# A change to a kernel

A Trainium2 kernel in raw Bass. Each change is traced through the code before it is run; then its result is given, and at the end why.

## The inputs

The reference program's inputs, by name, type and shape:

~~~text
x: float32 [32, 56, 128]
ctx_1024: float32 [32, 1500, 128]
L0_attn_Wq: float32 [128, 128]
L0_attn_Wkv: float32 [64, 128]
L0_attn_Wproj: float32 [128, 128]
L0_xattn_Wqkv: float32 [384, 128]
L0_xattn_Wout: float32 [128, 128]
L0_xattn_b_out: float32 [128]
L0_xattn_Wgate: float32 [128, 128]
L0_xattn_b_gate: float32 [128]
L0_xattn_gamma: float32 [128]
L0_xattn_beta: float32 [128]
L0_ffn_w_router: float32 [128, 8]
L0_ffn_b_router: float32 [8]
L0_ffn_w1: float32 [8, 128, 512]
L0_ffn_b1: float32 [8, 512]
L0_ffn_w2: float32 [8, 512, 128]
L0_ffn_b2: float32 [8, 128]
~~~

## The kernel

This version passes the check below. Parts that the changes do not touch are left out, as marked.

~~~python
from contextlib import ExitStack
import numpy as np
import concourse.bass as bass
from concourse import mybir
F32 = mybir.dt.float32
F32R = mybir.dt.float32r
U32 = mybir.dt.uint32
BF16 = mybir.dt.bfloat16
I32 = mybir.dt.int32
ALU = mybir.AluOpType
ACT = mybir.ActivationFunctionType
AX = mybir.AxisListType
B, T, D = 32, 56, 128
S = 1500
NH, HD = 16, 8
NKV = 4
N = B * T
TP = 2 * T
NT = N // TP
CH = 125
NC = S // CH
KB = 500
NB = S // KB
HQ = NH * T
NP = B // 2
HALF = HQ // 2
GH = 4
NG = NH // GH
GC = GH * T
VH = 2
NMX = HQ // 128
E, F, TOPK = 8, 512, 2
CAP = max(1, int(1.25 * N / E))
SLOTS = E * CAP
NQ = SLOTS // TP
FAR = 2 * SLOTS
PART = 64
NOWHERE = 4 * N
WHOLE = 1.5 * 2 ** 23
FT = F // 128
EPS_LN = 1e-5
EPS_NORM = 1e-6
VW = HD + 1
VROW = NH * VW + 14
NGRP = 4
BARRED = 1024
VAR_STEPS = 4
RSTD_STEPS = 5
BIAS_LEN = 128
HAT = 13
QC = 3
CQ = NC // QC
BQ = NC // 4
W_COLS = [("qk", D + NKV * HD), ("v", NKV * HD), ("proj", D), ("xq", D), ("xqp", D), ("xk", D),
          ("xv", D), ("out", D), ("gate", D), ("gamma", 1), ("beta", 1), ("b_out", D), ("b_gate", D),
          ("router", E), ("b_router", E)]
C_COLS = [("ident", 128), ("causal", T), ("mask8", NH // 2), ("mask16", NH), ("mask4", GH), ("cosq", T), ("sinq", T),
          ("cosa", HD), ("sina", HD), ("before", TP), ("ones", TP), ("iota", E), ("slot", E),
          ("edge", NQ + 1), ("within", TP), ("high", TOPK * NT), ("low", TOPK * NT)]
def columns(cols):
    at, out = 0, {}
    for name, n in cols:
        out[name] = (at, at + n)
        at += n
    return out, at
W_AT, W_N = columns(W_COLS)
C_AT, C_N = columns(C_COLS)
def strided(ap, dims, off=0):
    return bass.AP(ap.tensor, ap.offset + off, [list(ap.ap[0])] + [list(d) for d in dims])
def positive(eng, sem, value):
    if not isinstance(value, int) or value > 0:
        eng.wait_ge(sem, value)
class Own:
    def __init__(self, eng, sem):
        self.eng, self.sem, self.n = eng, sem, 0
    def mark(self, ins):
        ins.then_inc(self.sem, 1)
        self.n += 1
    def settle(self):
        self.eng.wait_ge(self.sem, self.n)
    def link(self, ins):
        self.mark(ins)
        self.settle()
class Core:
    def __init__(self, nc, ctx):
        self.nc, self.ctx = nc, ctx
    def sb(self, name, shape, dt=F32):
        return self.ctx.enter_context(self.nc.sbuf_tensor(name, shape, dt))
    def sem(self, name):
        return self.ctx.enter_context(self.nc.semaphore(name))
# ... lines 91 to 109 left out
PIECE = NC // NB
CTX_GOT = 16 * NB
CONTEXT_ARRAYS = ("stats", "apart", "square", "mean", "scaled", "rstd", "shift")
CONTEXT_SIGNALS = ("stats_made", "var_made", "rstd_made", "xn_made")
# ... lines 114 to 139 left out
def normalise_chunk(act, at, n, half, c):
    if c == 0:
        act.wait_ge(at["rstd_made"], RSTD_STEPS * (n + 1))
    x = at["xin"][0:CH, half, c, :]
    act.activation(x, x, ACT.Identity, bias=at["shift"][:, c:c + 1], scale=at["rstd"][:, c:c + 1])\
       .then_inc(at["xn_made"], 1)
def self_attention(nc, psum, wt, ct, x1, xq_split, start, tables, ins):
    x_rows, x_cols, wpack, cpack, ctx_in, rope, hats, nodes = ins
    hat_dram, node_dram = tables
    W = lambda n: wt[:, W_AT[n][0]:W_AT[n][1]]
    C = lambda n: ct[:, C_AT[n][0]:C_AT[n][1]]
    ident = C("ident")
    NQK = D + NKV * HD
    NHK = NH + NKV
    GT = NT // NGRP
    GN = GT * TP
    LANE = NKV * VW
    with ExitStack() as ctx:
# ... lines 158 to 214 left out
        BANKS = ((6, 7), (0, 1), (2, 3), (4, 5))
# ... lines 216 to 219 left out
        def _(sp):
            wide = W_AT["v"][1]
            sp.dma_start(wt[:, 0:wide], wpack[:, 0:wide]).then_inc(got_wq, 16)
            sp.dma_start(ct[:], cpack).then_inc(got_c, 16)
            sp.dma_start(node32[:], nodes).then_inc(table_got, 16)
            sp.dma_start(hat32[:], hats).then_inc(table_got, 16)
            sp.dma_start(wt[:, wide:], wpack[:, wide:]).then_inc(got_w, 16)
            sp.dma_start(xr[:], x_rows.rearrange("(t p) d -> p t d", p=TP)).then_inc(got_r, 16)
            for n in range(2):
                for r in range(NB):
                    piece = slice(PIECE * r, PIECE * (r + 1))
                    sp.dma_start(start["xin"][:, n, piece, :], ctx_in[n, :, piece]).then_inc(start["ctx_got"][n], 16)
            sp.dma_start(start["tab"][:], rope).then_inc(start["tab_got"], 16)
            sp.wait_ge(table_made, 2)
            sp.dma_start(hat_dram, hatr[:].bitcast(F32)).then_inc(table_put, 16)
            sp.dma_start(node_dram, noder[:].bitcast(F32)).then_inc(table_put, 16)
            for g in range(NGRP):
                sp.wait_ge(q_split, g + 1)
                few = slice(2 * GT * g, 2 * GT * (g + 1))
                for c in range(NG):
                    rows = slice(32 * c, 32 * c + 32)
                    for part, src in ((0, q_hi[rows, group(g)]), (1, q_lo[rows, g % 2, :])):
                        sp.dma_start(xq_split[part, few, :, c, :].rearrange("b r t -> r b t"),
                                     src.bitcast(F32).rearrange("r (b t) -> r b t", t=T)).then_inc(q_stored[g % 2], 16)
            for s in q_stored:
                sp.wait_ge(s, 16 * NG * NGRP)
            sp.wait_ge(table_put, 32)
# ... lines 247 to 270 left out
            def scores(n):
                pe.wait_ge(spread, n + 1)
                if n % GT == 0:
                    pe.wait_ge(kT_out, n // GT + 1)
                if n < 2:
                    pe.wait_ge(sq_out, n + 2)
                    pe.wait_ge(v_out, 2 * (n + 2))
                if n == 0:
                    pe.wait_ge(rounded, 1)
                    pe.wait_ge(padded, 1)
                if n >= 2:
                    pe.wait_ge(e_made, n - 1)
                i = n % GT
                for h in range(2):
                    for r in range(2):
                        at = (2 * i + r) * T
                        pe.matmul(psum[64 * r:64 * r + 64, 2 * (n % 2) + h, 0:HALF],
                                  kT[64 * h:64 * h + 64, (n // GT) % 2, at:at + 64],
                                  qbd[64 * h:64 * h + 64, n % 2, r, :, :], start=True, stop=False,
                                  skip_group_check=True)
                for h in range(2):
                    for r in range(2):
                        mm = pe.matmul(psum[64 * r:64 * r + 64, 2 * (n % 2) + h, 0:HALF],
                                       cr[64 * h:64 * h + T, 64 * h:64 * h + 64],
                                       strided(cr[64 * h:64 * h + T, 128:128 + T], [[0, NH // 2], [1, T]]),
                                       start=False, stop=True, skip_group_check=True)
                mm.then_inc(s_made, 1)
# ... lines 298 to 320 left out
            def turn_y(g):
                pe.wait_ge(y_made, 2 * (g + 1))
                for i in range(GT):
                    mm = pe.transpose(psum[:, 6, i * TP:(i + 1) * TP], y[:, g % 2, i, :], ident[0:TP, 0:TP])
                mm.then_inc(yT_made, 1)
            def output(g):
                pe.wait_ge(yT_out, g + 1)
                for i in range(GT):
                    mm = pe.matmul(psum[0:TP, 6, i * D:(i + 1) * D], yT[:, i * TP:(i + 1) * TP], W("proj"),
                                   start=True, stop=True)
                mm.then_inc(pr_made, 1)
            def turn_xn(g):
                pe.wait_ge(xn_made, GT * (g + 1))
                for i in range(GT):
                    mm = pe.transpose(psum[:, 7, i * TP:(i + 1) * TP], xn[:, i, :], ident[0:TP, 0:TP])
                mm.then_inc(xnT_made, 1)
            def queries(g, part):
                pe.wait_ge(xnT_out, g + 1)
                name, bank = (("xq", 7), ("xqp", 6))[part]
                pe.matmul(psum[:, bank, 0:GN], W(name), xnT[:], start=True, stop=True).then_inc(q_made, 1)
# ... lines 341 to 409 left out
            def queries_out(g):
                act.wait_ge(d_made, 2 * g + 1)
                if g >= 2:
                    act.wait_ge(spread, GT * (g - 1))
                act.copy(qT[:, g % 2, :], psum[:, 6, 0:GN]).then_inc(qT_out, 1)
            def exponential(n):
                act.wait_ge(s_made, n + 1)
                if n >= 3:
                    act.wait_ge(o_made, n - 2)
                act.activation(prob[:, n % 3, :].rearrange("p (a c) -> p a c", a=2),
                               psum[:, 2 * (n % 2):2 * (n % 2) + 2, 0:HALF], ACT.Exp,
                               scale=HD ** -0.5).then_inc(e_made, 1)
# ... lines 422 to 428 left out
            def yT_copy(g):
                act.wait_ge(yT_made, g + 1)
                if g:
                    act.wait_ge(pr_made, g)
                act.copy(yT[:], psum[:, 6, 0:GN]).then_inc(yT_out, 1)
# ... lines 434 to 448 left out
            def high_part(g):
                act.wait_ge(q_summed, g + 1)
                act.copy(q_hi[:, group(g)], q_sum[:, g % 2, :]).then_inc(q_rounded, 1)
            def lengths(first, beyond):
                act.wait_ge(nrm_in, beyond)
                act.activation(nrm[:, 1, first:beyond, :], nrm[:, 0, first:beyond, :], ACT.Sqrt).then_inc(nrm_out, 1)
# ... lines 455 to 496 left out
            def turned_part(g):
                dve.wait_ge(qk_out, g + 1)
                if g >= 2:
                    dve.wait_ge(d_made, 2 * (g - 1))
                own.mark(dve.tensor_tensor(heads(t1, g % 2), heads(qk, g),
                                           strided(C("cosa")[0:TP], [[0, GT * NHK], [1, HD]]), ALU.mult))
            def squares(g):
                dve.wait_ge(sq_out, g + 1)
                dve.tensor_reduce(nrm[:, 0, g, :], heads(sq, g), AX.X, ALU.add).then_inc(nrm_in, 1)
            def both_parts(g):
                dve.wait_ge(sin_made, 2 * (g + 1))
                own.settle()
                own.mark(dve.tensor_tensor(flat(t1, g % 2), flat(t1, g % 2), flat(t2, g % 2), ALU.add))
            def inverse(first, beyond):
                dve.wait_ge(nrm_out, 1 if first == 0 else 2)
                own.link(dve.tensor_scalar(nrm[:, 2, first:beyond, :], nrm[:, 1, first:beyond, :], EPS_NORM, None,
                                           ALU.add))
                own.link(dve.reciprocal(nrm[:, 0, first:beyond, :], nrm[:, 2, first:beyond, :]))
            def unit(g):
                own.settle()
                dve.tensor_tensor(heads(t1, g % 2), heads(t1, g % 2), strided(nrm[:, 0, g, :], [[1, GT * NHK], [0, HD]]),
                                  ALU.mult).then_inc(qn_made, 1)
            def keys_out(g):
                dve.wait_ge(d_made, 2 * g + 2)
                if g >= 2:
                    dve.wait_ge(s_made, GT * (g - 1))
                dve.tensor_copy(kT[:, g % 2, 0:GN], psum[:, 7, 0:GN]).then_inc(kT_out, 1)
# ... lines 524 to 567 left out
            def low_part(g):
                dve.wait_ge(q_rounded, g + 1)
                if g >= 2:
                    dve.wait_ge(q_stored[g % 2], 32 * NG)
                dve.tensor_tensor(q_lo[:, g % 2, :], q_sum[:, g % 2, :], q_hi[:, group(g)].bitcast(F32), ALU.subtract)\
                   .then_inc(q_split, 1)
# ... lines 574 to 590 left out
            turned_part(3)
            both_parts(3)
            unit(3)
            normalise(0)
            keys_out(2)
            first_norm(0)
            normalise(1)
            keys_out(3)
            first_norm(1)
            rotate_queries(0)
            low_part(0)
            dve.wait_ge(start["ctx_got"][0], CTX_GOT)
            for c in range(NC):
                dve.bn_stats(start["stats"][:, c, :], start["xin"][0:CH, 0, c, :]).then_inc(start["stats_made"], 1)
            variance(dve, start, 0)
            normalise(2)
            first_norm(2)
            rotate_queries(1)
            low_part(1)
            normalise(3)
            first_norm(3)
            rotate_queries(2)
            low_part(2)
            rotate_queries(3)
            low_part(3)
        @block.gpsimd
        def _(pool):
            pool.memset(start["vx"][:], 1.0)
            for m, value in enumerate((1.0 / D, -0.5)):
                pool.memset(start["whole"][:, m, :], value).then_inc(whole_made, 1)
            for m, value in enumerate((EPS_LN, -0.5)):
                pool.memset(known[:, m, :], value).then_inc(known_made, 1)
            pool.wait_ge(got_c, 16)
            own = Own(pool, own_p)
            def deviations(g):
                var, r, s2 = mv[:, :, 1], dev[:, g % 2, :], second[:, g % 2, :]
                a, b = work[:, 0, :], work[:, 1, :]
                if g == 0:
                    pool.wait_ge(known_made, 2)
                if g >= 2:
                    pool.wait_ge(xn_made, GT * (g - 1))
                pool.wait_ge(var_made, GT * (g + 1))
                own.link(pool.tensor_tensor(a, var, known[:, 0, :], ALU.add))
                pool.tensor_tensor(r, a, known[:, 1, :], ALU.pow).then_inc(dev_made, 1)
                pool.wait_ge(dev_made, g + 1)
                own.link(pool.tensor_tensor(a, var, r, ALU.mult))
                own.link(pool.tensor_tensor(b, a, r, ALU.mult))
                own.link(pool.tensor_tensor(a, b, known[:, 0, :], ALU.add))
                pool.tensor_tensor(s2, a, known[:, 1, :], ALU.pow).then_inc(second_made, 1)
            def swapped(g):
                pool.wait_ge(qk_out, g + 1)
                for a in range(2):
                    lo, hi = 4 * a, 4 - 4 * a
                    pool.tensor_tensor(heads(t2, g % 2)[:, :, lo:lo + 4], heads(qk, g)[:, :, hi:hi + 4],
                                       strided(C("sina")[0:TP], [[0, GT * NHK], [1, 4]], lo), ALU.mult)\
                        .then_inc(sin_made, 1)
            swapped(0)
            swapped(1)
            for n in range(NP):
                g, i = divmod(n, GT)
                if i == 0:
                    pool.wait_ge(qT_out, g + 1)
                if n >= 2:
                    pool.wait_ge(s_made, n - 1)
                at = 2 * i * T
                pool.tensor_tensor(qbd[:, n % 2, :, :, :],
                                   strided(qT[:, g % 2, at:at + TP], [[T, 2], [0, NH // 2], [1, T]]),
                                   strided(C("mask8"), [[0, 2], [1, NH // 2], [0, T]]), ALU.mult).then_inc(spread, 1)
                if n in (1, 3):
                    if n == 3:
                        pool.wait_ge(qn_made, 2)
                    else:
                        pool.wait_ge(qn_made, 1)
                    swapped(2 + n // 2)
                if n in (9, 13):
                    deviations((n - 9) // 4)
            deviations(2)
            deviations(3)
            pool.wait_ge(whole_made, 2)
            inverse_deviation(pool, start, 0)
def cross_attention(nc, psum, wt, ct, xq_split, tables, o_dram, start, ctx_in):
    hat_dram, node_dram = tables
    C = lambda n: ct[:, C_AT[n][0]:C_AT[n][1]]
    ident = C("ident")
    NVG = NH // VH
    OC = VH * T
    with ExitStack() as ctx:
        k = Core(nc, ctx)
        xin, tab, vx, qh, ctx_got, tab_got = (start[n] for n in ("xin", "tab", "vx", "qh", "ctx_got", "tab_got"))
        stats = start["stats"]
        stats_made, rstd_made, xn_made = (start[n] for n in ("stats_made", "rstd_made", "xn_made"))
        W = lambda n: wt[:, W_AT[n][0]:W_AT[n][1]]
        xT = k.sb("b_xT", [128, 2, S])
        kt = k.sb("b_kt", [128, NB, 2, KB])
        khi = k.sb("b_khi", [128, 2, S], F32R)
        klo = k.sb("b_klo", [128, 2, S], F32R)
        stack = k.sb("b_stack", [128, 2, NG, S], F32R)
        qs = k.sb("b_qs", [96, 2, NG, T])
        qstack = k.sb("b_qstack", [97 + 2 * HAT, 2, QC, NG, GC], F32R)
        qmax = k.sb("b_qmax", [128, 2, NH, T], F32R)
        prob = k.sb("b_prob", [CH, 4, HQ])
        mx = k.sb("b_mx", [128, NMX, NB])
        mx1 = k.sb("b_mx1", [128, NMX])
        mneg = k.sb("b_mneg", [NMX, 128], F32R)
        o_sb = k.sb("b_o", [128, 2 * VH, 2, T])
        q_got = [k.sem("b_q_even"), k.sem("b_q_odd")]
        stack_got = [k.sem("b_stack_even"), k.sem("b_stack_odd")]
        m_got = [k.sem("b_m_even"), k.sem("b_m_odd")]
        o_put = k.sem("b_o_put")
        bias_got = [[k.sem(f"b_bias_{b}_{j}") for j in range(QC)] for b in ("even", "odd")]
        hat_put = k.sem("b_hat_put")
        xT_made, xT_out, k_made, k_rot, k_crossed, k_turned, k_sum, k_hi, k_split = (
            k.sem("b_xT_made"), k.sem("b_xT_out"), k.sem("b_k_made"), k.sem("b_k_rot"), k.sem("b_k_crossed"),
            k.sem("b_k_turned"), k.sem("b_k_sum"), k.sem("b_k_hi"), k.sem("b_k_split"))
        v_made, v_out = k.sem("b_v_made"), k.sem("b_v_out")
        qm_made, qk_made = k.sem("b_qm_made"), k.sem("b_qk_made")
        g_made, g_red, g_max, gT_made, m_made = (k.sem("b_g_made"), k.sem("b_g_red"), k.sem("b_g_max"),
                                                 k.sem("b_gT_made"), k.sem("b_m_made"))
        s_made, e_made, pv_made, o_out = k.sem("b_s_made"), k.sem("b_e_made"), k.sem("b_pv_made"), k.sem("b_o_out")
        block = ctx.enter_context(nc.Block())
        BV, BX, BK = 4, 5, 6
        NU = NB * NMX
        UNIT_AT = 5
        UNITS = (1, 2, 2, 2) * NB
        assert sum(UNITS) == NU
        VALUES_AT = (3, 5, 7)
        FIRST, LAST = 2, 27
        def periods(eng, period):
            for p in range(-4, FIRST):
                period(0, p)
            with eng.Fori(FIRST // 2, (LAST + 1) // 2) as i:
                period(i, 0)
                period(i, 1)
            for p in range(LAST + 1, B):
                period(0, p)
        def live(i, n):
            return not isinstance(i, int) or 0 <= n < B
        def later(i, n):
            return live(i, n) and (not isinstance(i, int) or n > 0)
        def seq(i, n):
            return 2 * i + n
        def pair(i, n):
            return i + n // 2
        def units(p, c):
            n, at = (p + 2, c - UNIT_AT) if c >= UNIT_AT else (p + 1, c + NC - UNIT_AT)
            return n, range(sum(UNITS[:at]), sum(UNITS[:at + 1]))
        @block.sync
        def _(sp):
            def bias(n, c):
                row = 32 * (c // BQ)
                sp.dma_start(qstack[97:97 + 2 * HAT, n % 2, c % QC, :, :].rearrange("p g c -> p (g c)").bitcast(F32),
                             node_dram[row:row + 2 * HAT, (c % BQ) * HQ:(c % BQ + 1) * HQ])\
                  .then_inc(bias_got[n % 2][c % QC], 16)
            def first_rows():
                for b in range(2):
                    for g in range(NG):
                        sp.dma_start(stack[96:97 + 2 * HAT, b, g, :].bitcast(F32), hat_dram).then_inc(hat_put, 16)
                for n in range(2):
                    for c in range(QC):
                        bias(n, c)
            def next_context(i, n, r):
                positive(sp, xT_made, NB * (seq(i, n) - 2) + r + 1)
                piece = slice(PIECE * r, PIECE * (r + 1))
                sp.dma_start(xin[:, n % 2, piece, :], ctx_in[seq(i, n), :, piece]).then_inc(ctx_got[n % 2], 16)
            def next_queries(i, n):
                positive(sp, qk_made, QC * (seq(i, n) - 1))
                for row, part in ((0, 0), (1, 1), (2, 0)):
                    sp.dma_start(qs[32 * row:32 * row + 32, n % 2, :, :], xq_split[part, seq(i, n)])\
                      .then_inc(q_got[n % 2], 16)
            def stack_keys(i, n, g):
                if g == 0:
                    sp.wait_ge(k_split, NB * (seq(i, n) + 1))
                    positive(sp, s_made, NC * (seq(i, n) - 1))
                for row, part in ((0, khi), (1, khi), (2, klo)):
                    sp.dma_start(stack[32 * row:32 * row + 32, n % 2, g, :].bitcast(F32),
                                 part[32 * g:32 * g + 32, n % 2, :].bitcast(F32)).then_inc(stack_got[n % 2], 16)
            def negated_maxima(i, n):
                sp.wait_ge(m_made, seq(i, n) + 1)
                for j in range(QC):
                    sp.dma_start(qstack[96:97, n % 2, j, :, :].rearrange("p g c -> p (g c)").bitcast(F32),
                                 mneg[:].bitcast(F32)).then_inc(m_got[n % 2], 16)
            def sums(i, n):
                sp.wait_ge(o_out, seq(i, n) + 1)
                sp.dma_start(o_dram[pair(i, n)], o_sb[:]).then_inc(o_put, 16)
            def period(i, p):
                if isinstance(i, int) and p == -1:
                    first_rows()
                if live(i, p + 4) and (not isinstance(i, int) or p + 4 >= 2):
                    for r in range(NB):
                        next_context(i, p + 4, r)
                for c in range(NC):
                    if live(i, p) and (c + QC < NC or live(i, p + 2)):
                        sp.wait_ge(s_made, NC * seq(i, p) + c + 1)
                        bias(p, (c + QC) % NC)
                    if c in (2, 4, 6, 8) and live(i, p + 1):
                        stack_keys(i, p + 1, c // 2 - 1)
                    if c == 8 and live(i, p + 1):
                        negated_maxima(i, p + 1)
                    if c == 7 and live(i, p + 2):
                        next_queries(i, p + 2)
                    if c == 3 and (p - 1) % 2 and live(i, p - 1):
                        sums(i, p - 1)
            periods(sp, period)
            sums(0, B - 1)
            sp.wait_ge(o_put, 16 * B // 2)
        @block.tensor
        def _(pe):
            def values(i, n, c):
                positive(pe, e_made, NC * seq(i, n) + c + 1)
                if c == 0:
                    pe.wait_ge(v_out, NB * (seq(i, n) + 1))
                    positive(pe, o_out, seq(i, n))
                for half in range(NVG // 4):
                    for j in range(4):
                        g = 2 * j + half
                        mm = pe.matmul(psum[32 * j:32 * j + 32, BV, half * OC:(half + 1) * OC],
                                       vx[:, n % 2, c, VH * VW * g:VH * VW * g + 32],
                                       prob[:, c % 4, OC * g:OC * (g + 1)],
                                       start=(c == 0 and half == 0), stop=(c == NC - 1), skip_group_check=True)
                mm.then_inc(pv_made, 1)
            def scores(i, n, c):
                if c == 0 and n == 0 and isinstance(i, int):
                    pe.wait_ge(hat_put, 16 * 2 * NG)
                if c == 0:
                    pe.wait_ge(stack_got[n % 2], 16 * 3 * NG * (pair(i, n) + 1))
                    pe.wait_ge(qk_made, QC * (seq(i, n) + 1))
                    pe.wait_ge(m_got[n % 2], 16 * QC * (pair(i, n) + 1))
                pe.wait_ge(bias_got[n % 2][c % QC], 16 * (CQ * pair(i, n) + c // QC + 1))
                positive(pe, e_made, NC * seq(i, n) + c - 1)
                for g in range(NG):
                    mm = pe.matmul(psum[0:CH, 2 * (c % 2) + g // 2, GC * (g % 2):GC * (g % 2 + 1)],
                                   stack[0:97 + 2 * HAT, n % 2, g, c * CH:(c + 1) * CH],
                                   qstack[:, n % 2, c % QC, g, :], start=True, stop=True)
                mm.then_inc(s_made, 1)
            def turn(i, n, r):
                pe.wait_ge(xn_made, NC * seq(i, n) + PIECE * (r + 1))
                if r == 0:
                    positive(pe, k_crossed, NB * seq(i, n))
                else:
                    pe.wait_ge(xT_out, NB * seq(i, n) + r)
                for c in range(PIECE):
                    mm = pe.transpose(psum[:, BX, c * CH:(c + 1) * CH], xin[0:CH, n % 2, PIECE * r + c, :],
                                      ident[0:CH, 0:CH])
                mm.then_inc(xT_made, 1)
            def keys(i, n, r):
                if r == 0:
                    pe.wait_ge(xT_out, NB * (seq(i, n) + 1))
                if r == 1:
                    positive(pe, v_out, NB * (seq(i, n) - 1) + 1)
                if r == 2:
                    positive(pe, v_out, NB * seq(i, n))
                if r:
                    pe.wait_ge(k_crossed, NB * seq(i, n) + r)
                pe.matmul(psum[:, BX, 0:KB], W("xk"), xT[:, n % 2, r * KB:(r + 1) * KB],
                          start=True, stop=True).then_inc(k_made, 1)
            def vals(i, n, r):
                if r == 2:
                    pe.wait_ge(m_made, seq(i, n) + 1)
                elif not isinstance(i, int) or n + 1 < B:
                    pe.wait_ge(k_crossed, NB * (seq(i, n) + 1) + r + 1)
                elif r == 1:
                    pe.wait_ge(v_out, NB * seq(i, n) + 1)
                for c in range(PIECE):
                    at = (PIECE * r + c) * CH
                    mm = pe.matmul(psum[0:CH, BX, c * D:(c + 1) * D], xT[:, n % 2, at:at + CH], W("xv"),
                                   start=True, stop=True)
                mm.then_inc(v_made, 1)
            def maxima(i, n, j):
                r, m = divmod(j, NMX)
                if m == 0:
                    pe.wait_ge(k_hi, NB * seq(i, n) + r + 1)
                if j == 0:
                    pe.wait_ge(qm_made, seq(i, n) + 1)
                positive(pe, g_red, NU * seq(i, n) + j - 1)
                pe.matmul(psum[:, BK + (seq(0, n) * NU + j) % 2, 0:KB],
                          qmax[:, n % 2, :, :].rearrange("p h q -> p (h q)")[:, 128 * m:128 * (m + 1)],
                          khi[:, n % 2, r * KB:(r + 1) * KB], start=True, stop=True).then_inc(g_made, 1)
            def period(i, p):
                for c in range(NC):
                    if live(i, p):
                        scores(i, p, c)
                    n, js = units(p, c)
                    for j in js:
                        if live(i, n):
                            maxima(i, n, j)
                    if c in (0, 4, 8) and live(i, p + 2):
                        keys(i, p + 2, c // 4)
                    if c in VALUES_AT and live(i, p + 1):
                        vals(i, p + 1, VALUES_AT.index(c))
                    if c >= 9 and live(i, p + 3):
                        turn(i, p + 3, c - 9)
                    if c == 6 and live(i, p + 1):
                        pe.wait_ge(g_max, seq(i, p + 1) + 1)
                        pe.wait_ge(v_out, NB * seq(i, p + 1) + 2)
                        pe.transpose(psum[0:NMX, BX, 0:128], mx1[:], ident).then_inc(gT_made, 1)
                    for d in (2, 1):
                        if c == 0 and live(i, p - 1):
                            values(i, p - 1, NC - d)
                        if c and c % 2 == 0 and live(i, p):
                            values(i, p, c - d)
            periods(pe, period)
            values(0, B - 1, NC - 2)
            values(0, B - 1, NC - 1)
        @block.scalar
        def _(act):
            def out(i, n):
                act.wait_ge(pv_made, NC * (seq(i, n) + 1))
                if n % 2 == 0:
                    positive(act, o_put, 16 * pair(i, n))
                act.copy(o_sb[:, :, n % 2, :], psum[:, BV, 0:2 * OC].rearrange("p (c t) -> p c t", t=T))\
                   .then_inc(o_out, 1)
            def round_keys(i, n, r):
                act.wait_ge(k_sum, NB * seq(i, n) + r + 1)
                if r == 0:
                    positive(act, stack_got[n % 2], 16 * 3 * NG * pair(i, n))
                    positive(act, g_made, NU * (seq(i, n) - 1))
                act.copy(khi[:, n % 2, r * KB:(r + 1) * KB], kt[:, r, 0, :]).then_inc(k_hi, 1)
            NORM_AT = (2, 2, 4, 4, 4, 5, 6, 6, 8, 8, 9, 10)
            def period(i, p):
                for c in range(NC):
                    if live(i, p):
                        act.wait_ge(s_made, NC * seq(i, p) + c + 1)
                        positive(act, pv_made, NC * seq(i, p) + c - 3)
                        act.activation(prob[:, c % 4, :].rearrange("p (a c) -> p a c", a=2),
                                       psum[0:CH, 2 * (c % 2):2 * (c % 2) + 2, 0:HALF], ACT.Exp).then_inc(e_made, 1)
                    if c == 1 and live(i, p - 1):
                        out(i, p - 1)
                    if c in VALUES_AT and live(i, p + 1):
                        r, n = VALUES_AT.index(c), p + 1
                        act.wait_ge(v_made, NB * seq(i, n) + r + 1)
                        if r == 0:
                            positive(act, pv_made, NC * (seq(i, n) - 1))
                        act.copy(vx[:, n % 2, PIECE * r:PIECE * (r + 1), 0:NH * VW]
                                 .rearrange("p c (h d) -> p c h d", h=NH)[:, :, :, 0:HD],
                                 psum[0:CH, BX, 0:512].rearrange("p (c h d) -> p c h d", c=PIECE, h=NH))\
                           .then_inc(v_out, 1)
                    if c >= 9 and live(i, p + 3):
                        r, n = c - 9, p + 3
                        act.wait_ge(xT_made, NB * seq(i, n) + r + 1)
                        if r == 0:
                            positive(act, v_made, NB * (seq(i, n) - 1))
                            positive(act, k_made, NB * (seq(i, n) - 1))
                        act.activation(xT[:, n % 2, r * KB:(r + 1) * KB], psum[:, BX, 0:KB], ACT.Identity,
                                       bias=W("beta"), scale=W("gamma")).then_inc(xT_out, 1)
                    for t in range(NC):
                        if NORM_AT[t] == c and later(i, p + 3):
                            normalise_chunk(act, start, seq(i, p + 3), (p + 3) % 2, t)
                    if c in (3, 7, 11) and live(i, p + 2):
                        round_keys(i, p + 2, c // 4)
            periods(act, period)
            out(0, B - 1)
        @block.vector
        def _(dve):
            partner = [f // HD * HD + (f % HD + HD // 2) % HD for f in range(32)]
            def reduce(i, n, j):
                r, m = divmod(j, NMX)
                dve.wait_ge(g_made, NU * seq(i, n) + j + 1)
                if j == 0:
                    positive(dve, g_max, seq(i, n))
                dve.tensor_reduce(mx[:, m, r:r + 1], psum[:, BK + (seq(0, n) * NU + j) % 2, 0:KB], AX.X, ALU.max)\
                   .then_inc(g_red, 1)
            def rotate(i, n, r):
                t, rope = kt[:, r, :, :], tab[:, :, r * KB:(r + 1) * KB]
                dve.wait_ge(k_made, NB * seq(i, n) + r + 1)
                positive(dve, k_split, NB * (seq(i, n) - 1) + r + 1)
                dve.tensor_tensor(t[:, 0, :], psum[:, BX, 0:KB], rope[:, 0, :], ALU.mult).then_inc(k_rot, 1)
                dve.stream_shuffle(mask=partner, out=t[:, 1, :], in_=psum[:, BX, 0:KB]).then_inc(k_crossed, 1)
            def statistics(i, n, first):
                if first == 0:
                    dve.wait_ge(ctx_got[n % 2], CTX_GOT * (pair(i, n) + 1))
                    positive(dve, rstd_made, RSTD_STEPS * seq(i, n))
                for c in (first, first + 1):
                    dve.bn_stats(stats[:, c, :], xin[0:CH, n % 2, c, :]).then_inc(stats_made, 1)
            def negate(i, n):
                dve.wait_ge(gT_made, seq(i, n) + 1)
                positive(dve, m_got[(n - 1) % 2], 16 * QC * (pair(i, n - 1) + 1))
                dve.tensor_scalar(mneg[:], psum[0:NMX, BX, 0:128], -1.0, None, ALU.mult)\
                   .then_inc(m_made, 1)
            STATS_AT = (3, 3, 5, 6, 7, 9)
            def period(i, p):
                for c in range(NC):
                    n, js = units(p, c)
                    for j in js:
                        if live(i, n):
                            reduce(i, n, j)
                    if c in (0, 4, 8) and live(i, p + 2):
                        rotate(i, p + 2, c // 4)
                    if c == 4 and live(i, p + 1):
                        dve.wait_ge(g_red, NU * (seq(i, p + 1) + 1))
                        dve.tensor_reduce(mx1[:], mx[:], AX.X, ALU.max).then_inc(g_max, 1)
                    if c == 6 and live(i, p + 1):
                        negate(i, p + 1)
                    for t in range(NC // 2):
                        if STATS_AT[t] == c and later(i, p + 4):
                            statistics(i, p + 4, 2 * t)
                    if c == 9 and later(i, p + 4):
                        variance(dve, start, seq(i, p + 4))
            dve.wait_ge(tab_got, 16)
            periods(dve, period)
        @block.gpsimd
        def _(pool):
            mask4 = C("mask4")
            def spread_max(i, n):
                positive(pool, g_made, NU * (seq(i, n) - 1))
                at = seq(i, n) * T
                pool.tensor_tensor(qmax[:, n % 2, :, :], strided(qh[:, bass.ds(at, T)].bitcast(F32), [[0, NH], [1, T]]),
                                   strided(C("mask16"), [[1, NH], [0, T]]), ALU.mult).then_inc(qm_made, 1)
            def spread(i, n, j):
                if j == 0:
                    positive(pool, s_made, NC * (seq(i, n) - 1))
                    pool.wait_ge(q_got[n % 2], 48 * (pair(i, n) + 1))
                pool.tensor_tensor(qstack[0:96, n % 2, j, :, :].rearrange("p g (h q) -> p g h q", h=GH),
                                   strided(qs[:, n % 2, :, :], [[T, NG], [0, GH], [1, T]]),
                                   strided(mask4[0:96], [[0, NG], [1, GH], [0, T]]), ALU.mult).then_inc(qk_made, 1)
            def add_turned(i, n, r):
                t = kt[:, r, :, :]
                pool.wait_ge(k_crossed, NB * seq(i, n) + r + 1)
                pool.tensor_tensor(t[:, 1, :], t[:, 1, :], tab[:, 1, r * KB:(r + 1) * KB], ALU.mult)\
                    .then_inc(k_turned, 1)
                pool.wait_ge(k_turned, NB * seq(i, n) + r + 1)
                pool.tensor_tensor(t[:, 0, :], t[:, 0, :], t[:, 1, :], ALU.add).then_inc(k_sum, 1)
            def low_keys(i, n, r):
                cols = slice(r * KB, (r + 1) * KB)
                pool.wait_ge(k_hi, NB * seq(i, n) + r + 1)
                pool.tensor_tensor(klo[:, n % 2, cols], kt[:, r, 0, :], khi[:, n % 2, cols].bitcast(F32),
                                   ALU.subtract).then_inc(k_split, 1)
            def period(i, p):
                if live(i, p + 1):
                    low_keys(i, p + 1, 2)
                if later(i, p + 3):
                    inverse_deviation(pool, start, seq(i, p + 3))
                if live(i, p + 2):
                    add_turned(i, p + 2, 0)
                if live(i, p + 1):
                    spread(i, p + 1, 0)
                    spread(i, p + 1, 1)
                if live(i, p + 2):
                    add_turned(i, p + 2, 1)
                    low_keys(i, p + 2, 0)
                if live(i, p + 1):
                    spread(i, p + 1, 2)
                if live(i, p + 2):
                    add_turned(i, p + 2, 2)
                    low_keys(i, p + 2, 1)
                if live(i, p + 3):
                    spread_max(i, p + 3)
            periods(pool, period)
def mix_and_experts(nc, psum, wt, ct, x1, o_dram, tokens, made, ins, out):
    w1, b1, w2, b2 = ins
    token_rows = tokens.rearrange("(n t p) d -> p n t d", n=TOPK, p=TP)
    made_rows = made.rearrange("(n t p) d -> p n t d", n=TOPK, p=TP)
    W = lambda n: wt[:, W_AT[n][0]:W_AT[n][1]]
    C = lambda n: ct[:, C_AT[n][0]:C_AT[n][1]]
    ident = C("ident")
    OC = VH * T
    SEG = N // 4
    with ExitStack() as ctx:
        k = Core(nc, ctx)
        o = k.sb("c_o", [128, NT, 2 * VH, TP])
        att = k.sb("c_att", [TP, NT, D])
        gated = k.sb("c_gated", [TP, NT, D])
        x2 = k.sb("c_x2", [TP, NT, D])
        cT = k.sb("c_cT", [128, N])
        x2T = cT
        rden = k.sb("c_rden", [TP, 2, 2 * NH])
        mv = k.sb("c_mv", [TP, NT, 2])
        stats = k.sb("c_stats", [TP, NT, 6])
        rstd = k.sb("c_rstd", [TP, 2, NT])
        rt = k.sb("c_rt", [TP, 8, NT, E])
        col = k.sb("c_col", [TP, 2, NT])
        top = k.sb("c_top", [TP, NT, 8])
        topi = k.sb("c_topi", [TP, NT, 8], U32)
        topf = k.sb("c_topf", [TP, NT, 8])
        rowf = k.sb("c_rowf", [TP, TOPK, NT])
        block_of = k.sb("c_block_of", [TP, TOPK * NT])
        within = k.sb("c_within", [TP, TOPK * NT])
        parts = k.sb("c_parts", [TP, TOPK * NT, 2 * NQ], BF16)
        hot = k.sb("c_hot", [TP, TOPK * NT, TP], BF16)
        found = k.sb("c_found", [TP, 6, NQ])
        back = k.sb("c_back", [TP, NQ], U32)
        wk = k.sb("c_wk", [TP, TOPK, NT])
        w1s = k.sb("c_w1", [128, E, F])
        w2s = k.sb("c_w2", [128, E, FT, D])
        b1s = k.sb("c_b1", [128, E, FT])
        b2s = k.sb("c_b2", [128, E])
        hid = k.sb("c_hid", [128, 2, FT, CAP])
        xb = k.sb("c_xb", [TP, NQ, D])
        xbT = k.sb("c_xbT", [128, SLOTS])
        obT = k.sb("c_obT", [128, SLOTS])
        picked = o[0:TP].rearrange("p b c t -> p (b c t)")[:, 0:TOPK * NT * D]\
                        .rearrange("p (n t d) -> p n t d", n=TOPK, t=NT)
        y = att
        rest = TOPK * NT * D
        reached = o[0:TP].rearrange("p b c t -> p (b c t)")[:, rest:rest + TOPK * NT * (NQ + 1)]\
                         .rearrange("p (q j) -> p q j", j=NQ + 1)
        rest += TOPK * NT * (NQ + 1)
        run = o[0:TP].rearrange("p b c t -> p (b c t)")[:, rest + TOPK * NT * NQ:rest + TOPK * NT * NQ + 2 * (8 + NT) * E]\
                     .rearrange("p (n t e) -> p n t e", n=2, e=E)
        inside = o[0:TP].rearrange("p b c t -> p (b c t)")[:, rest:rest + TOPK * NT * NQ]\
                        .rearrange("p (q j) -> p q j", j=NQ)
        got_o, got_f = [k.sem(f"c_got_o_{n}") for n in range(4)], k.sem("c_got_f")
        own_v = k.sem("c_own_v")
        oT_made, att_out, aT_made, aT_out, w_made, a_out, cT_made, cT_out, g_made, g_out, sig_out = (
            k.sem("c_oT_made"), k.sem("c_att_out"), k.sem("c_aT_made"), k.sem("c_aT_out"), k.sem("c_w_made"),
            k.sem("c_a_out"), k.sem("c_cT_made"), k.sem("c_cT_out"), k.sem("c_g_made"), k.sem("c_g_out"),
            k.sem("c_sig_out"))
        std_in, std_out, x2_made, x2T_made, x2T_out, l_made = (
            k.sem("c_std_in"), k.sem("c_std_out"), k.sem("c_x2_made"), k.sem("c_x2T_made"), k.sem("c_x2T_out"),
            k.sem("c_l_made"))
        e_in, e_out, sel_made, p_made, hot_made = (
            k.sem("c_e_in"), k.sem("c_e_out"), k.sem("c_sel"), k.sem("c_p_made"), k.sem("c_hot"))
        cleared, zeroed, kept = k.sem("c_cleared"), k.sem("c_zeroed"), k.sem("c_kept")
        queued = [k.sem(f"c_queued_{n}") for n in range(NQ // 4)]
        bT_made, bT_out, h_made, h_out, z_made, z_out = (k.sem("c_bT_made"), k.sem("c_bT_out"), k.sem("c_h_made"),
                                                         k.sem("c_h_out"), k.sem("c_z_made"), k.sem("c_z_out"))
        zT_made, zT_out = k.sem("c_zT_made"), k.sem("c_zT_out")
        less_made = k.sem("c_less_made")
        placed, found_made, index_made, shifted = (k.sem("c_placed"), k.sem("c_found_made"), k.sem("c_index_made"),
                                                   k.sem("c_shifted"))
        got = [k.sem(f"c_got_{n}") for n in range(4)]
        fin, stored = k.sem("c_fin"), k.sem("c_stored")
        weights_made, second_weighted = k.sem("c_weights_made"), k.sem("c_second_weighted")
        block = ctx.enter_context(nc.Block())
        @block.sync
        def _(sp):
            for n in range(4):
                sp.dma_start(o[:, 4 * n:4 * n + 4].rearrange("p b c t -> p b (c t)"),
                             o_dram[4 * n:4 * n + 4].rearrange("b p c s t -> p b (c s t)")).then_inc(got_o[n], 16)
            sp.wait_ge(cleared, 1)
            for n in range(TOPK):
                sp.dma_start(made_rows[:, n], xb[:, 0:NT, :]).then_inc(zeroed, 16)
            sp.dma_start(w1s[:], w1).then_inc(got_f, 16)
            sp.dma_start(w2s[:], w2).then_inc(got_f, 16)
            sp.dma_start(b1s[:], b1).then_inc(got_f, 16)
            sp.dma_start(b2s[:], b2).then_inc(got_f, 16)
            sp.wait_ge(x2_made, NT)
            for n in range(4):
                for c in range(TOPK):
                    sp.dma_start(token_rows[:, c, 4 * n:4 * n + 4, :], x2[:, 4 * n:4 * n + 4, :]).then_inc(kept, 16)
            sp.wait_ge(placed, 16 * NQ)
            for n in range(4):
                for c in range(TOPK):
                    sp.dma_start(picked[:, c, 4 * n:4 * n + 4, :], made_rows[:, c, 4 * n:4 * n + 4, :])\
                      .then_inc(got[n], 16)
            out_rows = out.rearrange("(t p) d -> p t d", p=TP)
            for n in range(4):
                sp.wait_ge(fin, 4 * n + 4)
                sp.dma_start(out_rows[:, 4 * n:4 * n + 4, :], gated[:, 4 * n:4 * n + 4, :]).then_inc(stored, 16)
            sp.wait_ge(zeroed, 16 * TOPK)
            sp.wait_ge(stored, 64)
        @block.gpsimd
        def _(pool):
            pool.wait_ge(cT_made, 4)
            pool.tensor_tensor(gated[:], gated[:], x1[:], ALU.subtract).then_inc(less_made, 1)
            last = slice(NT - 4, NT)
            pool.wait_ge(less_made, 1)
            pool.tensor_tensor(x1[:, last, :], x1[:, last, :], x1[:, last, :], ALU.add).then_inc(less_made, 1)
            pool.wait_ge(less_made, 2)
            pool.wait_ge(sig_out, 1)
            pool.tensor_tensor(gated[:, last, :], gated[:, last, :], x2[:, last, :], ALU.mult).then_inc(less_made, 1)
            pool.wait_ge(less_made, 3)
            pool.tensor_tensor(gated[:, last, :], gated[:, last, :], x1[:, last, :], ALU.add).then_inc(less_made, 1)
            pool.wait_ge(index_made, 1)
            pool.tensor_tensor(parts[:, :, 0:NQ], inside, strided(C("high")[0:TP], [[1, TOPK * NT], [0, NQ]]),
                               ALU.mult).then_inc(less_made, 1)
            pool.wait_ge(index_made, 2)
            pool.wait_ge(kept, 16 * 4 * TOPK)
            pool.wait_ge(zeroed, 16 * TOPK)
            for j in range(NQ):
                pool.indirect_dma_start(
                    out=xb[:, j, :], out_offset=None, in_=tokens,
                    in_offset=bass.IndirectOffsetOnAxis(ap=back[:, j:j + 1], axis=0), bounds_check=TOPK * N - 1,
                    oob_is_err=False).then_inc(queued[j // 4], 16)
            for n in range(NQ // 2):
                pool.wait_ge(zT_out, n + 1)
                for j in range(2 * n, 2 * n + 2):
                    pool.indirect_dma_start(
                        out=made, out_offset=bass.IndirectOffsetOnAxis(ap=back[:, j:j + 1], axis=0),
                        in_=xb[:, j, :], in_offset=None, bounds_check=TOPK * N - 1, oob_is_err=False)\
                        .then_inc(placed, 16)
            for n in range(1, 4):
                part = picked[:, 1, 4 * n:4 * n + 4, :]
                pool.wait_ge(second_weighted, 4 * (n + 1))
                pool.tensor_tensor(part, part, x2[:, 4 * n:4 * n + 4, :], ALU.add).then_inc(less_made, 1)
        GROUPS = [-(-(e + 1) * CAP // (4 * TP)) for e in range(E)]
        def turn(pe, made, waited, src, rows, bank):
            for t in range(NT):
                pe.wait_ge(waited, t + 1)
                mm = pe.transpose(psum[:, bank + t // 4, (t % 4) * TP:(t % 4 + 1) * TP], src[:, t, :],
                                  ident[0:rows, 0:rows])
                if t % 4 == 3:
                    mm.then_inc(made, 1)
# ... lines 1183 to 1233 left out
            def turn_in(n):
                pe.wait_ge(queued[n], 64)
                positive(pe, bT_out, n)
                for i in range(4):
                    mm = pe.transpose(psum[:, 5, i * TP:(i + 1) * TP], xb[:, 4 * n + i, :], ident[0:TP, 0:TP])
                mm.then_inc(bT_made, 1)
# ... lines 1240 to 1282 left out
        def _(act):
            def evacuate(made, out_sem, dst):
                for n in range(4):
                    act.wait_ge(made, n + 1)
                    act.copy(dst[:, n * SEG:(n + 1) * SEG], psum[:, 4 + n, 0:SEG]).then_inc(out_sem, 1)
            evacuate(aT_made, aT_out, cT)
            act.wait_ge(w_made, 4)
            evacuate(cT_made, cT_out, cT)
            act.wait_ge(g_out, 4)
            act.activation(x2[:], x2[:], ACT.Sigmoid).then_inc(sig_out, 1)
            act.wait_ge(std_in, 1)
            act.activation(rstd[:, 0, :], rstd[:, 0, :], ACT.Sqrt).then_inc(std_out, 1)
            evacuate(x2T_made, x2T_out, x2T)
            act.wait_ge(e_in, 1)
            act.activation(rt[:, 1, :, :], rt[:, 0, :, :], ACT.Exp).then_inc(e_out, 1)
            act.wait_ge(got_f, 64)
            brought = 0
            for e in range(E):
                while brought < GROUPS[e]:
                    act.wait_ge(bT_made, brought + 1)
                    act.copy(xbT[:, brought * SEG:(brought + 1) * SEG], psum[:, 5, 0:SEG]).then_inc(bT_out, 1)
                    brought += 1
                for f in range(FT):
                    act.wait_ge(h_made, FT * e + f + 1)
                    if e >= 2:
                        act.wait_ge(z_made, e - 1)
                    act.activation(hid[:, e % 2, f, :], psum[:, f, 0:CAP], ACT.Gelu, bias=b1s[:, e, f:f + 1])\
                       .then_inc(h_out, 1)
            def finish(n):
                act.wait_ge(shifted, n + 1)
                for t in range(4 * n, 4 * n + 4):
                    act.activation(gated[:, t, :], y[:, t, :], ACT.Identity, bias=col[:, 0, t:t + 1],
                                   scale=rstd[:, 1, t:t + 1]).then_inc(fin, 1)
            def weighted(n):
                act.wait_ge(got[n], 16 * TOPK)
                for t in range(4 * n, 4 * n + 4):
                    act.activation(picked[:, 1, t, :], picked[:, 1, t, :], ACT.Copy, scale=wk[:, 1, t:t + 1])\
                       .then_inc(second_weighted, 1)
            act.wait_ge(weights_made, 1)
            weighted(0)
            for n in range(4):
                if n < 3:
                    weighted(n + 1)
                act.wait_ge(std_in, 2 + n)
                act.activation(rstd[:, 0, 4 * n:4 * n + 4], rstd[:, 0, 4 * n:4 * n + 4], ACT.Sqrt).then_inc(std_out, 1)
                if n >= 1:
                    finish(n - 1)
            finish(3)
        @block.vector
        def _(dve):
# ... lines 1333 to 1400 left out
            Q = TOPK * NT
# ... lines 1402 to 1434 left out
            def expert_out(e):
                dve.wait_ge(z_made, e + 1)
                dve.tensor_scalar(obT[:, e * CAP:(e + 1) * CAP], psum[:, 4, 0:CAP], b2s[:, e:e + 1], None,
                                  ALU.add).then_inc(z_out, 1)
            def rows_out(n):
                dve.wait_ge(zT_made, n + 1)
                dve.wait_ge(bT_made, (2 * n + 1) // 4 + 1)
                dve.tensor_copy(xb[:, 2 * n:2 * n + 2, :],
                                psum[0:TP, 6 + n % 2, 0:2 * D].rearrange("p (t d) -> p t d", t=2)).then_inc(zT_out, 1)
# ... lines 1444 to 1453 left out
            def finish(n):
                q = slice(4 * n, 4 * n + 4)
                dve.wait_ge(std_out, 2 + n)
                own.link(dve.reciprocal(rstd[:, 1, q], rstd[:, 0, q]))
                dve.scalar_tensor_tensor(out=col[:, 0, q], in0=mv[:, q, 0], scalar=-1.0, in1=rstd[:, 1, q],
                                         op0=ALU.mult, op1=ALU.mult).then_inc(shifted, 1)
# ... lines 1460 to 1483 left out
def decoder_layer(nc, x_rows, x_cols, ctx_in, wpack, cpack, rope, hats, nodes, w1, b1, w2, b2, out):
    xq_split = nc.dram_tensor("xq_split", [2, B, 32, NG, T], F32, kind="Internal").ap()
    node_dram = nc.dram_tensor("bias_nodes", [128, BQ * HQ], F32, kind="Internal").ap()
    o_dram = nc.dram_tensor("o_sums", [NT, 128, 2 * VH, 2, T], F32, kind="Internal").ap()
    tokens = nc.dram_tensor("tokens", [TOPK * N, D], F32, kind="Internal").ap()
    made = nc.dram_tensor("made", [TOPK * N, D], F32, kind="Internal").ap()
    with ExitStack() as ctx:
        k = Core(nc, ctx)
        psum = ctx.enter_context(nc.psum_tensor("psum", [128, 8, 512], F32))
# ... lines 1493 to 1503 left out
        hat_dram = nc.dram_tensor("bias_hats", [1 + 2 * HAT, S], F32, kind="Internal").ap()
# ... lines 1505 to 1508 left out
def resize_weights(n_in, n_out):
    step = n_in / n_out
    at = (np.arange(n_out) + 0.5) * step - 0.5
    w = np.maximum(0.0, 1.0 - np.abs(at[None, :] - np.arange(n_in)[:, None]) / max(step, 1.0))
    return w / w.sum(0, keepdims=True)
def rotary(positions, width):
    half = width // 2
    inv = (np.float32(1.0) / np.float32(10000.0) ** (np.arange(0, width, 2, dtype=np.float32) / np.float32(width)))
    ang = (np.arange(positions, dtype=np.float32)[:, None] * inv[None, :].astype(np.float32)).astype(np.float32)
    cos, sin = np.cos(ang.astype(np.float64)), np.sin(ang.astype(np.float64))
    return np.concatenate([cos, cos], 1), np.concatenate([-sin, sin], 1), half
def half_precision_pair(a):
    a = a.astype(np.float32)
    bits = a.view(np.uint32).astype(np.uint64)
    hi = ((bits + 0x800) & 0xFFFFF000).astype(np.uint32).view(np.float32)
    return hi, (a - hi).astype(np.float32)
def constants():
    c = np.zeros((128, C_N), np.float32)
    def put(name, a):
        lo, _ = C_AT[name]
        c[:a.shape[0], lo:lo + a.shape[1]] = a
# ... lines 1530 to 1545 left out
    put("iota", np.tile(np.arange(E), (128, 1)))
    put("slot", np.tile(np.arange(E) * CAP, (128, 1)))
# ... lines 1548 to 1550 left out
    put("edge", np.tile(TP * np.arange(NQ + 1), (128, 1)))
    put("within", np.tile(np.arange(TP), (128, 1)))
# ... lines 1553 to 1573 left out
def kernel(x, ctx_1024, L0_attn_Wq, L0_attn_Wkv, L0_attn_Wproj, L0_xattn_Wqkv, L0_xattn_Wout, L0_xattn_b_out,
# ... lines 1575 to 1602 left out
    args = [nc.dram_tensor(n, v.shape, F32, kind="ExternalInput").ap() for n, v in arrays.items()]
    out = nc.dram_tensor("out", (N, D), F32, kind="ExternalOutput").ap()
# ... lines 1605 to 1608 left out
~~~

## The check

Each version is built for the chip and then run in the instruction-level simulator with its race detector on. The run must end, and the outputs must be finite and agree with the reference within bounds. A version can fail by a data race, a semaphore race, a deadlock, NaN or inf, wrong values, a read of memory that it has not written, or a refusal by the build. The simulator fills memory that was never written with NaN and refuses most reads of bytes that still belong to an earlier tile.

## Change 1, to the kernel above

~~~diff
--- before.py
+++ after.py
@@ -788,7 +788,7 @@
                         negated_maxima(i, p + 1)
                     if c == 7 and live(i, p + 2):
                         next_queries(i, p + 2)
-                    if c == 3 and (p - 1) % 2 and live(i, p - 1):
+                    if c == 5 and (p - 1) % 2 and live(i, p - 1):
                         sums(i, p - 1)
             periods(sp, period)
             sums(0, B - 1)
@@ -867,6 +867,11 @@
                           khi[:, n % 2, r * KB:(r + 1) * KB], start=True, stop=True).then_inc(g_made, 1)
             def period(i, p):
                 for c in range(NC):
+                    for d in (3, 2):
+                        if c in (0, 2) and c < d and live(i, p - 1):
+                            values(i, p - 1, NC + c - d)
+                        if c % 2 == 0 and c >= d and live(i, p):
+                            values(i, p, c - d)
                     if live(i, p):
                         scores(i, p, c)
                     n, js = units(p, c)
@@ -883,14 +888,9 @@
                         pe.wait_ge(g_max, seq(i, p + 1) + 1)
                         pe.wait_ge(v_out, NB * seq(i, p + 1) + 2)
                         pe.transpose(psum[0:NMX, BX, 0:128], mx1[:], ident).then_inc(gT_made, 1)
-                    for d in (2, 1):
-                        if c == 0 and live(i, p - 1):
-                            values(i, p - 1, NC - d)
-                        if c and c % 2 == 0 and live(i, p):
-                            values(i, p, c - d)
             periods(pe, period)
-            values(0, B - 1, NC - 2)
-            values(0, B - 1, NC - 1)
+            for d in (3, 2, 1):
+                values(0, B - 1, NC - d)
         @block.scalar
         def _(act):
             def out(i, n):
@@ -913,7 +913,7 @@
                         positive(act, pv_made, NC * seq(i, p) + c - 3)
                         act.activation(prob[:, c % 4, :].rearrange("p (a c) -> p a c", a=2),
                                        psum[0:CH, 2 * (c % 2):2 * (c % 2) + 2, 0:HALF], ACT.Exp).then_inc(e_made, 1)
-                    if c == 1 and live(i, p - 1):
+                    if c == 3 and live(i, p - 1):
                         out(i, p - 1)
                     if c in VALUES_AT and live(i, p + 1):
                         r, n = VALUES_AT.index(c), p + 1
~~~

### Trace

1. The diff, hunk by hunk.
   - Sync `period`: `sums(i, p - 1)` moves from c == 3 to c == 5. It touches `o_out`, `o_put`, `o_sb` and `o_dram`.
   - Tensor `period`, new block before `scores(i, p, c)`: calls `values` for d in (3, 2). It touches bank BV = 4, `vx`, `prob`, and semaphores `e_made`, `v_out`, `o_out`, `pv_made`.
   - Tensor `period`, old block after the transpose (d in (2, 1)) is removed. The waits inside `values` move with the calls.
   - Tensor tail: `values(0, B - 1, NC - d)` for d = 3, 2, 1, so chunks 9, 10, 11.
   - Scalar `period`: `out(i, p - 1)` moves from c == 1 to c == 3. It touches bank 4, `o_sb`, `pv_made`, `o_put`, `o_out`.

2. Is each chunk of `values` still issued once and in order? NC is 12.
   - c = 0: d = 3 gives values(p-1, 9), and d = 2 gives values(p-1, 10).
   - c = 2: d = 3 satisfies `c in (0, 2) and c < d`, giving values(p-1, 11). For d = 2, `c < d` is false and `c >= d` is true, giving values(p, 0).
   - c = 4 gives 1, 2; c = 6 gives 3, 4; c = 8 gives 5, 6; c = 10 gives 7, 8.
   - The next period supplies 9, 10, 11, and the tail supplies 9, 10, 11 for p = 31.
   - Periods run -4..1 unrolled, 2..27 in the loop (i from 1 to 13), then 28..31. At p = 0, `live(0, -1)` is false, so nothing is issued for period -1.
   The sequence is 0..11 per batch element, with the same total of `pv_made` increments. The count holds.

3. Do the `e_made` waits in the moved calls close a cycle? values(p, c-2) waits for e_made >= 12p + c - 1. The following scores(p, c) waits for `NC * seq(i, n) + c - 1`, the same number. That exponential needs s_made of 12p + c - 1, supplied by scores(p, c-2), already issued. No cycle comes from `e_made`.

4. Does the exponential's `prob` wait close a cycle? `positive(act, pv_made, NC * seq(i, p) + c - 3)` asks for values through c - 4.
   - c = 4 asks for values through 0, issued at c = 2.
   - c = 5 asks through 1, issued at c = 4.
   - c = 3 asks for pv_made >= 12p, so chunk 11 of p-1, issued at c = 2 before scores(p, 3).
   - c = 1 asks through chunk 9 of p-1, issued at c = 0.
   Each producer precedes in the tensor queue the scores that the exponential also needs. The four `prob` slots are covered.

5. What does values(p, 0) wait for besides `e_made`? The lines are:
   `if c == 0: pe.wait_ge(v_out, NB * (seq(i, n) + 1))` and `positive(pe, o_out, seq(i, n))`.
   - `v_out`: for n = p it asks for 3(p+1). The scalar engine made these copies at c = 3, 5, 7 of period p-1, so that wait closes.
   - `o_out`: it asks for p, meaning out(p-1) has completed. This protects bank 4 while the scalar engine still reads it, because values(p, 0) has start=True in that bank.

6. Where is out(p-1) issued now? The scalar body at one c is:
   `if live(i, p): act.wait_ge(s_made, NC * seq(i, p) + c + 1)`, then the exponential, then `if c == 3 and live(i, p - 1): out(i, p - 1)`.
   So out(p-1) sits behind a wait for s_made >= 12p + 4, the increment from scores(p, 3).

7. First trip, p = 0: `positive` with value 0 emits no `o_out` wait, and `live(0, -1)` is false, so there is no out. Tensor issues values(0, 0), scores 2 to 11, and values up to chunk 8. s_made reaches 12. Nothing stops here.

8. Second trip, p = 1, still unrolled.
   - Tensor c = 0: values(0, 9) and values(0, 10) need e_made 10 and 11; both arrive. scores(1, 0) makes s_made 13.
   - Tensor c = 1: scores(1, 1) makes s_made 14.
   - Tensor c = 2: values(0, 11) needs e_made 12, and pv_made becomes 12. Then values(1, 0) needs e_made >= 13, v_out >= 6, and o_out >= 1.
   - o_out is 0. Its only increments are in `out`, called at scalar c == 3 and in the final out(0, B - 1).
   - Scalar: c = 0 and c = 1 pass with s_made 13 and 14. At c = 2 it waits for s_made >= 15, which scores(1, 2) gives.
   - scores(1, 2) stands after values(1, 0) in the tensor program, because the new block precedes `scores(i, p, c)`.
   The tensor engine waits for o_out = 1, and the scalar engine waits for s_made = 15 and afterwards 16 before it can reach out(0, 0).

9. Can another queue or a reordering break this? The waits are instructions in each engine's own stream. The Trainium skill's PSUM page states strict FIFO for ScalarE and says matmuls start and complete in program order; the tensor engine's reordering only pulls weight loads ahead. No other engine increments `s_made` or `o_out`. The cycle is closed on every schedule.

10. Does the old order explain that the cycle is new? Before, values(1, 0) followed scores(1, 2), and out(0) was at scalar c == 1, needing only s_made 14 and pv_made 12. values(0, 11) was issued at tensor c = 0. The move of out to c == 3 joined with values ahead of scores creates the dependence; neither the sync hunk nor the tail affects it.

11. Remaining places, briefly.
    - Sync sums(0) would run at p = 2, c == 5 ((p-1) % 2 is 1) after out(1) at scalar c == 3. Its `bias` wait there asks only for scores through c = 5, and it is never reached.
    - The `vx` copy at scalar c = 3 waits for pv_made 12p before overwriting the other batch's slot, so reads of chunk 11 are covered.
    - Bank 4 is read by `out` after pv_made 12(p), and values(p, 0) waits for `o_out`, so no race appears before the stop.
    - Shapes and operands are unchanged, so no build rule is newly touched by them.
    - `variance`, `inverse_deviation` and the like are partly left out; the diff alters none of them.

12. Weighing: the one fault found is certain, in the second period of cross attention, at tensor c = 2 of p = 1. No race, uninitialised read or wrong value was found earlier. The forecast is that tensor and scalar engines wait on each other for ever through `o_out` and `s_made`.

Verdict before the run: it deadlocks (chance of passing: 2 in 100).

### Result

The version deadlocked.

~~~text
DeadlockException: Deadlock detected!
simulate(): machine quiescent with 49 timeline(s) still parked — deadlock:
  core 0 I-1419: parked on SemWait { wait: SyncWait { sync_type: semaphore, id: 193, ant_name: Some("b_s_made"), wait_mode: sem_ge_imm, wait_value: Some(15), wait_reg: None }, receive_overhead_ns: 0 }
  core 0 I-2312: parked on SemWait { wait: SyncWait { sync_type: semaphore, id: 196, ant_name: Some("b_o_out"), wait_mode: sem_ge_imm, wait_value: Some(1), wait_reg: None }, receive_overhead_ns: 29 }
  core 0 I-4421: parked on SemWait { wait: SyncWait { sync_type: semaphore, id: 193, ant_name: Some("b_s_made"), wait_mode: sem_ge_imm, wait_value: Some(15), wait_reg: None }, receive_overhead_ns: 4 }
  core 0 I-5234: parked on SemWait { wait: SyncWait { sync_type: semaphore, id: 188, ant_name: Some("b_g_made"), wait_mode: sem_ge_imm, wait_value: Some(58), wait_reg: None }, receive_overhead_ns: 7 }
[cut]
~~~

## Trying a fix

Step 8 of the trace found this: one printed timeline is parked on `b_o_out` at 1, two on `b_s_made` at 15. The shown list is cut. A repair must place `out(0, 0)` before the scalar wait for 15; restoring scalar `c == 1` does so and keeps the new `values` order.

~~~diff
--- before.py
+++ after.py
@@ -914,5 +914,5 @@
                         act.activation(prob[:, c % 4, :].rearrange("p (a c) -> p a c", a=2),
                                        psum[0:CH, 2 * (c % 2):2 * (c % 2) + 2, 0:HALF], ACT.Exp).then_inc(e_made, 1)
-                    if c == 3 and live(i, p - 1):
+                    if c == 1 and live(i, p - 1):
                         out(i, p - 1)
                     if c in VALUES_AT and live(i, p + 1):
~~~

At scalar c == 1, `out` needs `pv_made` of 12p, which the tensor engine supplies at c == 2 before it waits for `o_out` of p. That tensor work needs only exponentials already issued. The scalar engine now waits there for chunk 11, a new stall that closes no cycle found in the printed code. The later `sums` still precedes the next even `out`. A left-out fault remains the smaller risk. Chance of passing: 93 in 100.

The patched version passed the check.

The pass confirms that placing `out` ahead of the wait for 15 cures the fault; it was not run on a chip. "A repair must" is too strong: `values` chunk 0 placed after `scores(i, p, 3)` would do too (not run). "needs only exponentials already issued" holds for the `values` call of chunk 11 alone: between `scores(i, p, 1)` and that call the tensor queue also passes the `maxima` of c == 1, which waits for `k_hi` and `g_red`. The patch gives up the later `out`; the moved `sums` was not tested alone.

## Why change 1 failed

The deciding rule is in the code: a wait blocks the later instructions of its own stream, so an increment on which the wait itself depends, directly or through another engine, must not stand behind it. Before the change `scores(i, p, 2)` preceded `values` chunk 0, and `out` stood at scalar c == 1, behind scores 0 and 1 alone. A chip would hang too: the Trainium skill's page Debugging Trainium Hangs names an unsatisfiable set of semaphore waits as a cause.

The trace in hindsight. The forecast was right, and step 8 decided it.

Step 10 is false in "joined with values ahead of scores creates the dependence": moving `out` to c == 3 suffices alone. In the old order values(1, 0) still precedes scores(1, 3), while out(0) would need `s_made` 12 + 3 + 1 = 16 (not run). Values ahead of scores, with `out` at c == 1, is the patched version, and it passes.

Step 11 is loose in "Sync sums(0) would run at p = 2": the call is `sums(i, p - 1)`, there for batch element 1, which stores pair 0; the period and the order after out(1) are right.

The result settles step 9's question whether anything else could break the cycle. No deciding step rested on left-out lines.

To carry over. When a buffer's evacuation is moved later in one engine's chunk loop, or its next writer earlier in another's, compare the count the evacuation must first see with the increments issued before the writer's wait for it, starting at the second trip.
